# A change to a kernel

A Trainium2 kernel in Tile for eight cores. Each change is traced through the code before it is run; then its result is given, and at the end why.

## The inputs

From the reference program:

~~~python
kernel_name = 'mk_adaln_d1_jaxref_r4_0a29e5'
_drawn_inputs = setup_float32
def setup_float32(seed: int=0):
    np.random.seed(seed)
    _w = jnp.asarray
    def _L0_attn_setup():
        import jax, jax.numpy as jnp
        import numpy as np
        B, C, L = (64, 128, 1024)
        key = jax.random.key(0)
        x = jax.random.normal(key, (B, C, L), dtype=jnp.float32)
        return {'x': x}
    _L0_attn_in = _L0_attn_setup()
    def _L0_ffn_setup():
        import jax, jax.numpy as jnp
        import numpy as np
        D_MODEL = 1024
        D_FF = 2752
        key = jax.random.key(0)
        k1, k2, k3, k4 = jax.random.split(key, 4)
        x = jax.random.normal(k1, (2, 512, D_MODEL), dtype=jnp.float32)
        W_gate = jax.random.normal(k2, (D_FF, D_MODEL), dtype=jnp.float32) * D_MODEL ** (-0.5)
        W_up = jax.random.normal(k3, (D_FF, D_MODEL), dtype=jnp.float32) * D_MODEL ** (-0.5)
        W_down = jax.random.normal(k4, (D_MODEL, D_FF), dtype=jnp.float32) * D_FF ** (-0.5)
        return {'x': x, 'W_gate': W_gate, 'W_up': W_up, 'W_down': W_down}
    _L0_ffn_in = _L0_ffn_setup()
    _L0_c = _w((lambda *s: np.random.randn(*s).astype(np.float32) * 0.05)(2, 1024))
    _L0_wmod = _w((lambda *s: np.random.randn(*s).astype(np.float32) * 0.05)(1024, 6 * 1024) * 1024 ** (-0.5))
    _d = {'L0_attn_x': _L0_attn_in['x'], 'L0_ffn_W_gate': _L0_ffn_in['W_gate'], 'L0_ffn_W_up': _L0_ffn_in['W_up'], 'L0_ffn_W_down': _L0_ffn_in['W_down'], 'L0_c': _L0_c, 'L0_wmod': _L0_wmod}
    _x0 = _d['L0_attn_x']
    _d['L0_attn_x'] = jax.random.normal(jax.random.fold_in(jax.random.key(0), 1), (2, 2048, 1024), dtype=_x0.dtype)
    del _x0
    return _d
def setup_float32(seed=0):
    import zlib
    import numpy as np
    out = dict(_drawn_inputs(seed))
    spreads = {}
    factors = {}
    for name, (base, spread) in spreads.items():
        noise = np.random.default_rng([zlib.crc32(name.encode()), seed]).standard_normal(out[name].shape)
        drawn = base * np.exp(spread * noise) if base else spread * noise
        out[name] = jnp.asarray(drawn.astype(out[name].dtype))
    for name, factor in factors.items():
        out[name] = (out[name] * factor).astype(out[name].dtype)
    return out
def setup_inputs():
    return {k: jnp.asarray(v).astype(jnp.bfloat16) for k, v in setup_float32(0).items()}
~~~

## The kernel

This version passes the check below.

~~~python
import numpy as np
import concourse.bass as bass
import concourse.tile as tile
from concourse import mybir
from concourse.masks import make_identity
from concourse.replica_groups import get_cc_xor_peer_info
ALL = ("core_a", "core_b", "hbm")
BF = mybir.dt.bfloat16
F32 = mybir.dt.float32
ACTF = mybir.ActivationFunctionType
ALU = mybir.AluOpType
GROUPS = [list(range(8))]
NB = 8
NJ = 21
LEFT = 64
CHUNKS = [[0, 1, 2, 3, 4], [5, 6, 7, 8, 9], [10, 11, 12, 13, 14], [15, 16, 17, 18, 19, 20, 21]]
WDCH = [list(range(0, 11)), list(range(11, 22))]
def input_shard_spec():
    return {
        "L0_attn_x": (None, ALL, None),
        "L0_ffn_W_gate": (None, ALL),
        "L0_ffn_W_up": (None, ALL),
        "L0_ffn_W_down": (ALL, None),
    }
def kernel(tc, ins, outs):
    nc = tc.nc
    x_d = ins["L0_attn_x"]
    wg_d = ins["L0_ffn_W_gate"]
    wu_d = ins["L0_ffn_W_up"]
    wd_d = ins["L0_ffn_W_down"]
    c_d = ins["L0_c"]
    wm_d = ins["L0_wmod"]
    out = outs[0]
    sel_d = nc.inline_tensor(np.kron(np.eye(2), np.tile(np.eye(5), (8, 1))).astype(np.float32), name="sel_tab")
    hl_d = nc.inline_tensor(np.kron(np.eye(8), np.tile(np.eye(2), (2, 1))).astype(np.float32), name="hl_tab")
    big = tc.tile_pool(name="big", bufs=1)
    per = tc.tile_pool(name="per", bufs=1)
    wrk = tc.tile_pool(name="wrk", bufs=3)
    with big as big, per as per, wrk as wrk, tc.tile_pool(name="drp", bufs=1, space=bass.MemoryType.DRAM) as drp:
        A0 = 0
        B0 = 45056
        C0 = B0 + 47104
        D0 = C0 + 22528
        E0 = D0 + 5120
        F0 = E0 + 8192
        H20 = F0 + 11008
        X10 = H20 + 8192
        XK0 = X10 + 8192
        def tl(pool, shape, dt, name, **k):
            return pool.tile(shape, dt, name=name, **k)
        ch_cols = [sum(256 if j < NJ else 128 for j in ch) for ch in CHUNKS]
        ch_off = [A0, A0 + 20480, B0, B0 + 20480]
        V, SC, GP, PE = nc.vector, nc.scalar, nc.gpsimd, nc.tensor
        SC.preload_act_table_set("natural_log_exp_and_others")
        c_sb = tl(per, [16, 128], BF, "c_sb")
        SC.dma_start(c_sb[:], c_d[:, :].rearrange("b (k p) -> (b k) p", p=128))
        sel = tl(per, [80, 10], F32, "sel")
        hl = tl(per, [32, 16], F32, "hl")
        selb = tl(per, [80, 10], BF, "selb")
        SC.dma_start(sel[:], sel_d[:, :])
        SC.dma_start(hl[:], hl_d[:, :])
        pid = nc.sync.partition_id()
        xs = tl(big, [128, 4, 1024], BF, "xs", offset=B0)
        for i in (0, 2, 1, 3):
            nc.sync.dma_start(xs[:, i, :], x_d[i // 2, (i % 2) * 128:(i % 2 + 1) * 128, :])
        wm = [tl(big, [128, 8, 384], BF, f"wm{h}", offset=B0 + 8192 + 6144 * h) for h in range(2)]
        def load_wm(h):
            for u in range(2):
                nc.sync.dma_start(
                    wm[h][:, 4 * u:4 * u + 4, :],
                    wm_d[512 * u:512 * (u + 1), bass.ds(pid * 384 + 3072 * h, 384)].rearrange("(k p) c -> p k c", p=128))
        NE = 5
        wgu_e = [tl(big, [128, NE * 128], BF, f"w_e{u}", offset=D0 + 2560 * u) for u in range(2)]
        LN = NJ - 2 * NE
        LR = NJ - NE
        w_c1 = [tl(big, [128, NE * 4, 32], BF, f"w_c1{u}", offset=B0 + 1280 * u) for u in range(2)]
        w_lt = [tl(big, [128, LN * 4, 32], BF, f"w_lt{u}", offset=B0 + 20480 + 3072 * u) for u in range(2)]
        w_lf = [tl(big, [128, 2, 32], BF, f"w_lf{u}", offset=B0 + 20480 + 3072 * u + 2816) for u in range(2)]
        wd_e = tl(big, [128, 4, NE * 32], BF, "wd_e", offset=C0 + 12288)
        wd_r = tl(big, [128, 4, LR * 32], BF, "wd_r", offset=C0 + 12288 + 1280)
        wd_lf = tl(big, [64, 4, 32], BF, "wd_lf", offset=C0 + 12288 + 5376)
        def load_early(j0, j1):
            for w_sb, w_d in zip(wgu_e, (wg_d, wu_d)):
                v = w_d[0:NE * 128, :].rearrange("(p j) d -> p j d", j=NE)
                nc.sync.dma_start(w_sb[:, j0 * 128:j1 * 128].rearrange("p (j d) -> p j d", d=128), v[:, j0:j1, :])
        def load_squares(w_sb, w_d, j0, j1):
            v = w_d[NE * 128:NJ * 128, :].rearrange("(h r) d -> h r d", h=32)
            for i in range(4):
                nc.sync.dma_start(w_sb[32 * i:32 * i + 32], v[:, 4 * (j0 - NE):4 * (j1 - NE), 32 * i:32 * i + 32])
        def load_late():
            for w_sb, w_d in zip(w_c1, (wg_d, wu_d)):
                load_squares(w_sb, w_d, NE, 2 * NE)
            for w_sb, w_f, w_d in zip(w_lt, w_lf, (wg_d, wu_d)):
                load_squares(w_sb, w_d, 2 * NE, NJ)
                v = w_d[NJ * 128:2752, :].rearrange("(n h) d -> h n d", h=32)
                for i in range(4):
                    nc.sync.dma_start(w_f[32 * i:32 * i + 32], v[:, :, 32 * i:32 * i + 32])
            for i in range(4):
                for w_sb, o, n in ((wd_e, 0, NE * 32), (wd_r, NE * 128, LR * 32)):
                    nc.sync.dma_start(w_sb[32 * i:32 * i + 32], wd_d[:, o + n * i:o + n * (i + 1)].rearrange("(q a) f -> a q f", a=32))
            for i in range(2):
                nc.sync.dma_start(wd_lf[32 * i:32 * i + 32],
                                  wd_d[:, 2688 + 32 * i:2720 + 32 * i].rearrange("(q a) f -> a q f", a=32))
        load_wm(0)
        load_early(0, NE)
        load_wm(1)
        ident = tl(per, [128, 128], BF, "ident")
        make_identity(nc, ident[:])
        oh = tl(per, [128, 64], BF, "oh")
        V.memset(oh[:], 0.0)
        V.memset(oh[:, 31:32], 1.0)
        ones = tl(per, [128, 128], BF, "ones")
        V.memset(ones[:], 1.0 / 1024.0)
        epst = tl(per, [128, 1], F32, "epst")
        V.memset(epst[:], 1e-5)
        stage = [tl(big, [128, ch_cols[i]], BF, f"stage{i}", offset=F0 + 2560 * i) for i in range(4)]
        stage_d = [tl(per, [128, 11, 128], BF, f"stage_d{i}") for i in range(2)]
        V.memset(stage_d[1][:, 10, :], 0.0)
        x1T = tl(big, [128, NB, 512], BF, "x1T", offset=X10)
        h2 = tl(big, [128, NB, 512], BF, "h2", offset=H20)
        strow = tl(big, [128, 2, 256], BF, "strow", offset=B0 + 36864)
        K1 = tl(per, [128, 3, 8], F32, "K1")
        K2 = tl(per, [128, 3, 8], F32, "K2")
        K3 = tl(per, [128, 3, 8], F32, "K3")
        K4 = tl(per, [128, 3, 8], F32, "K4")
        GP.memset(K2[:, 2, :], 0.0)
        GP.memset(K3[:, 0, :], 0.0)
        def chunk_groups(alloc, evac, step=6):
            blocks = [(128 * (2 * j + u), wgu_e[u][:, j * 128:(j + 1) * 128]) for j in CHUNKS[0] for u in range(2)]
            def one(grp):
                pt = alloc([128, 1024], BF, "ptw")
                o0 = grp[0][0]
                for (o, src) in grp:
                    PE.transpose(pt[:, o - o0:o - o0 + 128], src, ident[:])
                e = grp[-1][0] + 128
                evac(stage[0][:, o0:e], pt[:, 0:e - o0])
            return [lambda g=blocks[n:n + step]: one(g) for n in range(0, len(blocks), step)]
        def turn_w(i):
            js = [j for j in CHUNKS[i] if j < NJ]
            src = w_c1 if i == 1 else w_lt
            o = js[0] - (NE if i == 1 else 2 * NE)
            dst = stage[i][:, 0:len(js) * 256].rearrange("p (j u h n) -> p j u n h", u=2, n=4, h=32)
            for u in range(2):
                for q in range(len(js)):
                    V.transpose(dst[:, q, u], src[u][:, 4 * (o + q):4 * (o + q) + 4, :])
            if len(js) < len(CHUNKS[i]):
                for u in range(2):
                    V.transpose(stage[i][:, len(js) * 256 + 64 * u:len(js) * 256 + 64 * u + 64],
                                w_lf[u][:].rearrange("p n d -> p (n d)"))
        def turn_wd(js):
            for j in js:
                if j < NE:
                    V.transpose(stage_d[j // 11][:, j % 11, :], wd_e[:].rearrange("p q (h j) -> p j q h", j=NE)[:, j])
                elif j < NJ:
                    V.transpose(stage_d[j // 11][:, j % 11, :],
                                wd_r[:].rearrange("p q (h j n) -> p j q h n", h=8, n=4)[:, j - NE])
                else:
                    V.transpose(stage_d[j // 11][0:LEFT, j % 11, :], wd_lf[:].rearrange("p q h -> p (q h)"))
        wgu = [None] * 4
        def send_chunk(i):
            wgu[i] = tl(big, [128, 8, ch_cols[i]], BF, f"wgu{i}", offset=ch_off[i])
            with tc.collective(replica_groups=GROUPS, shared_outs=[wgu[i][:]], sems=1, stream=f"w{i % 2}") as cc:
                inc = cc.remote_dma_broadcast_einops(wgu[i][:], stage[i][:], remote_sem=cc.sems[0], repeat="R p f -> S p R f")
                cc.wait_inc(cc.sems[0], inc, acquire=[wgu[i][:]])
        psA = tc.tile_pool(name="psA", bufs=1, space=bass.MemoryType.PSUM)
        ET = mybir.EngineType
        sched = tc.manual_schedule(engines={ET.PE, ET.DVE, ET.Activation})
        sched.__enter__()
        with psA as ps:
            def trt(shape, dt, name):
                return tl(ps, shape, dt, name, tag="tr", bufs=2)
            def rowt(name):
                return tl(ps, [128, 512], F32, name, tag="row", bufs=2)
            def xbt(name):
                return tl(ps, [128, 512], F32, name, tag="xb", bufs=4)
            z = tl(big, [128, 4, 1024], BF, "z", offset=B0 + 20480)
            mv = tl(per, [128, 4, 2], F32, "mv")
            rs = tl(per, [128, 4], F32, "rs")
            junk = tl(big, [128, 1024], BF, "junk", offset=C0 + 20480)
            nm = tl(per, [128, 2], F32, "nm")
            qaa = tl(big, [128, 2, 1024], BF, "qaa", offset=C0)
            qab = tl(big, [128, 2, 1024], BF, "qab", offset=C0 + 4096)
            qbb = tl(big, [128, 2, 1024], BF, "qbb", offset=C0 + 8192)
            st = [tl(per, [128, 2, 6], F32, f"st{i}") for i in range(4)]
            def bn(i, h):
                V.bn_stats(st[i][:, h, :], xs[:, i, 512 * h:512 * (h + 1)])
            def aggr(i):
                V.bn_aggr(mv[:, i, :], st[i][:].rearrange("p a b -> p (a b)"))
            def rstd(i, sc=1.0):
                SC.activation(rs[:, i:i + 1], mv[:, i, 1:2], ACTF.Ln, bias=epst[:], scale=sc)
                SC.activation(rs[:, i:i + 1], rs[:, i:i + 1], ACTF.Exp, scale=-0.5)
            def zap(i):
                V.tensor_scalar(z[:, i, :], xs[:, i, :], mv[:, i, 0:1], rs[:, i:i + 1], op0=ALU.subtract, op1=ALU.mult)
            sp = xbt("sp")
            seen = [0]
            def tsum(q, t, src):
                for g in range(4):
                    PE.matmul(sp[32 * g:32 * g + 32, 0:256], oh[:, 31 - q:63 - q], src[:, t, 256 * g:256 * (g + 1)],
                              start=(seen[0] == 0), stop=(seen[0] == 9), tile_position=(0, 32 * g), skip_group_check=True)
                seen[0] += 1
            cT = tl(per, [128, 16], F32, "cT")
            th = tl(per, [128, 16], F32, "th")
            scT = tl(per, [128, 2, 16], BF, "scT")
            ps_c = trt([128, 16], BF, "ps_c")
            PE.transpose(ps_c[:], c_sb[:], ident[0:16, 0:16])
            bn(0, 0)
            bn(0, 1)
            aggr(0)
            SC.activation(junk[:], xs[:, 2, :], ACTF.Copy, accum_out=nm[:, 0:1])
            rstd(0)
            SC.activation(th[:], ps_c[:], ACTF.Exp, scale=-1.0)
            bn(1, 0)
            V.tensor_scalar(nm[:, 1:2], nm[:, 0:1], -1.0 / 1024.0, None, op0=ALU.mult)
            V.tensor_scalar(mv[:, 2, 0:1], nm[:, 0:1], 1.0 / 1024.0, None, op0=ALU.mult)
            SC.activation(junk[:], xs[:, 2, :], ACTF.Square, bias=nm[:, 1:2], accum_out=mv[:, 2, 1:2])
            bn(1, 1)
            aggr(1)
            V.tensor_copy(cT[:], ps_c[:])
            GP.tensor_scalar(th[:], th[:], 1.0, None, op0=ALU.add)
            zap(0)
            V.reciprocal(th[:], th[:])
            GP.tensor_tensor(th[:], th[:], cT[:], op=ALU.mult)
            GP.tensor_copy(scT[:, 0, :], th[:])
            GP.tensor_tensor(scT[:, 1, :], th[:], scT[:, 0, :], op=ALU.subtract)
            rstd(2, 1.0 / 1024.0)
            rstd(1)
            bn(3, 0)
            zap(2)
            GP.tensor_tensor(qbb[:, 0, :], z[:, 2, :], z[:, 2, :], op=ALU.mult)
            bn(3, 1)
            aggr(3)
            zap(1)
            SC.activation(qaa[:, 0, :], z[:, 0, :], ACTF.Square)
            rstd(3)
            SC.activation(qaa[:, 1, :], z[:, 1, :], ACTF.Square)
            V.tensor_tensor(qab[:, 0, :], z[:, 0, :], z[:, 2, :], op=ALU.mult)
            zap(3)
            V.tensor_tensor(qab[:, 1, :], z[:, 1, :], z[:, 3, :], op=ALU.mult)
            SA, CA, GA = range(3)
            scv = scT[:].rearrange("p u (b k) -> p (u b) k", k=8)
            def mod_rows(h):
                pm = rowt(f"pm{h}")
                for k in range(8):
                    PE.matmul(pm[0:4, 0:384], scv[:, :, k], wm[h][:, k, :], start=(k == 0), stop=(k == 7))
                row = tl(per, [4, 384], F32, f"modrow{h}")
                SC.copy(row[:], pm[0:4, 0:384])
                G = tl(per, [32, 384], F32, f"modG{h}")
                with tc.collective(replica_groups=GROUPS, shared_outs=[G[:]], sems=1, stream=f"mod{h}") as cc:
                    inc = cc.remote_dma_broadcast_einops(G[:], row[:], remote_sem=cc.sems[0], repeat="R b f -> S (R b) f")
                    cc.wait_inc(cc.sems[0], inc, acquire=[G[:]])
                return G
            def mod_cols(h, G, alloc):
                pc = alloc(f"pc{h}")[:, 0:48].rearrange("p (j c) -> p j c", j=3)
                for j in range(3):
                    PE.matmul(pc[:, j, :], G[:, j * 128:(j + 1) * 128], hl[:], start=True, stop=True)
                m = tl(per, [128, 2, 3, 8], F32, f"mod{h}")
                for b in range(2):
                    V.tensor_copy(
                        m[:, b].rearrange("p c k -> p (c k)").rearrange("p (r j) -> p r j", j=3),
                        pc.rearrange("p j (r b) -> p b r j", b=2)[:, b])
                return m
            za, zb = z[:, 0:2, :], z[:, 2:4, :]
            warm = trt([128, 512], F32, "warm")
            for _ in range(44):
                PE.matmul(warm[:, 0:128], ident[:], ident[:], start=True, stop=True)
            QAA, QAB, QBB, QZA, QZB = range(5)
            tsum(QZA, 0, za)
            tsum(QZB, 0, zb)
            G0 = mod_rows(0)
            V.tensor_tensor(qbb[:, 1, :], z[:, 3, :], z[:, 3, :], op=ALU.mult)
            tsum(QAA, 0, qaa)
            tsum(QAB, 0, qab)
            tsum(QZA, 1, za)
            tsum(QAA, 1, qaa)
            tsum(QZB, 1, zb)
            tsum(QBB, 0, qbb)
            tsum(QAB, 1, qab)
            tsum(QBB, 1, qbb)
            SC.copy(strow[:, 0, :], sp[:, 0:256])
            V.tensor_tensor(strow[:, 1, :], sp[:, 0:256], strow[:, 0, :], op=ALU.subtract)
            stG = [tl(big, [80, 512], BF, f"stG{x}", offset=E0 + 1024 * x) for x in range(2)]
            with tc.collective(replica_groups=GROUPS, shared_outs=[q[:] for q in stG], sems=1, stream="stat") as cc:
                inc = 0
                for g in range(4):
                    inc += cc.remote_dma_broadcast_einops(
                        stG[g // 2][40 * (g % 2):40 * (g % 2) + 40, :], strow[32 * g:32 * g + 5].rearrange("p u f -> p (u f)"),
                        remote_sem=cc.sems[0], repeat="R q f -> S (R q) f")
                cc.wait_inc(cc.sems[0], inc, acquire=[q[:] for q in stG])
            w0 = [SC.copy, V.tensor_copy]
            for f in chunk_groups(lambda sh, dt, nm: tl(ps, sh, dt, nm, tag="xb", bufs=4), lambda d, q: w0.pop(0)(d, q), 8):
                f()
            V.tensor_copy(selb[:], sel[:])
            send_chunk(0)
            def clamp(eng, dst, src, shape):
                m = tl(wrk, shape, F32, "cl_m", tag="cl_m")
                s = tl(wrk, shape, F32, "cl_s", tag="cl_s")
                eng.scalar_tensor_tensor(m[:], src, -1.0, src, op0=ALU.mult, op1=ALU.max)
                eng.tensor_scalar(m[:], m[:], 0.25, None, op0=ALU.max)
                eng.tensor_scalar(s[:], src, 0.0, 2.0, op0=ALU.is_ge, op1=ALU.mult)
                eng.scalar_tensor_tensor(dst, s[:], -1.0, m[:], op0=ALU.add, op1=ALU.mult)
            NP = 4
            dg = tl(big, [128, 2, NB, 128], BF, "dg", offset=B0 + 8192)
            xb = [None] * NB
            def base_x(k):
                xb[k] = trt([128, 512], F32, f"xb{k}") if k in (2, 3) else (rowt if k in (4, 5) else xbt)(f"xb{k}")
                for i in range(4):
                    PE.matmul(xb[k][:, i * 128:(i + 1) * 128], xs[:, i, k * 128:(k + 1) * 128], ident[:], start=(i == 0), stop=False,
                              skip_group_check=True)
            def base_g(k):
                for b in range(2):
                    PE.matmul(xb[k][:, 256 * b:256 * (b + 1)], dg[:, b, k, :], hT[:, k, 256 * b:256 * (b + 1)], start=False,
                              stop=(k >= 6), skip_group_check=True)
            ptz = {}
            def z_tr(blk):
                pt = trt([128, 2, 512], BF, "ptz")
                for u in range(2):
                    for i in range(4):
                        PE.transpose(pt[:, u, i * 128:(i + 1) * 128], z[:, i, (blk + u) * 128:(blk + u + 1) * 128], ident[:])
                ptz[blk] = pt
            mod = mod_cols(0, G0, rowt)
            z_tr(6)
            z_tr(0)
            A1 = tl(per, [128, 2, 8], F32, "A1")
            V.tensor_scalar(A1[:], mod[:, :, CA, :], 1.0, None, op0=ALU.add)
            g1 = tl(per, [128, 2, 8], F32, "g1")
            gg = tl(per, [128, 2, 8], F32, "gg")
            clamp(V, g1[:], mod[:, :, GA, :], [128, 2, 8])
            V.tensor_scalar(gg[:], g1[:], 2.0, None, op0=ALU.mult)
            Aa, Ab, sa_, sb_ = A1[:, 0, :], A1[:, 1, :], mod[:, 0, SA, :], mod[:, 1, SA, :]
            GP.tensor_tensor(K1[:, 0, :], Aa, Aa, op=ALU.mult)
            GP.tensor_tensor(K1[:, 1, :], Aa, Ab, op=ALU.mult)
            GP.tensor_tensor(K1[:, 2, :], Ab, Ab, op=ALU.mult)
            GP.tensor_tensor(K2[:, 1, :], Aa, sb_, op=ALU.mult)
            GP.tensor_tensor(K3[:, 1, :], Ab, sa_, op=ALU.mult)
            hT = tl(big, [128, NB, 512], BF, "hT", offset=B0 + 28672)
            Dt = tl(big, [128, NB, 256], BF, "Dt", offset=C0 + 12288)
            def h_blocks(blk, eng, mid=None, pre=False):
                if blk not in ptz:
                    z_tr(blk)
                pt = ptz[blk]
                if pre:
                    mid()
                    mid = None
                for u in range(2):
                    k = blk + u
                    for b in range(2):
                        hs = slice(256 * b, 256 * b + 256)
                        if eng is SC:
                            SC.activation(hT[:, k, hs], pt[:, u, hs], ACTF.Identity,
                                          bias=mod[:, b, SA, k:k + 1], scale=A1[:, b, k:k + 1])
                        else:
                            V.tensor_scalar(hT[:, k, hs], pt[:, u, hs], A1[:, b, k:k + 1], mod[:, b, SA, k:k + 1],
                                            op0=ALU.mult, op1=ALU.add)
                    if u == 0 and mid is not None:
                        mid()
            def dmake(k):
                V.tensor_tensor(Dt[:, k, :], hT[:, k, 256:512], hT[:, k, 0:256], op=ALU.subtract)
            def dgmake(eng, k):
                for b in range(2):
                    eng.tensor_scalar(dg[:, b, k, :], ident[:], gg[:, b, k:k + 1], None, op0=ALU.mult)
            V.scalar_tensor_tensor(K2[:, 0, :], Aa, 2.0, sa_, op0=ALU.mult, op1=ALU.mult)
            V.scalar_tensor_tensor(K3[:, 2, :], Ab, 2.0, sb_, op0=ALU.mult, op1=ALU.mult)
            V.scalar_tensor_tensor(K4[:, 0, :], sa_, 2048.0, sa_, op0=ALU.mult, op1=ALU.mult)
            V.scalar_tensor_tensor(K4[:, 1, :], sa_, 2048.0, sb_, op0=ALU.mult, op1=ALU.mult)
            V.scalar_tensor_tensor(K4[:, 2, :], sb_, 2048.0, sb_, op0=ALU.mult, op1=ALU.mult)
            h_blocks(6, SC)
            h_blocks(0, V)
            G1 = mod_rows(1)
            for k in range(4):
                dgmake(GP, k)
            for k in (6, 7):
                GP.tensor_tensor(Dt[:, k, :], hT[:, k, 256:512], hT[:, k, 0:256], op=ALU.subtract)
            def dg1(b, k):
                V.tensor_scalar(dg[:, b, k, :], ident[:], gg[:, b, k:k + 1], None, op0=ALU.mult)
            ps_q = rowt("ps_q")[:, 0:40].rearrange("p (q k) -> p q k", k=8)
            E = tl(per, [128, 2, 2, 8], F32, "E")
            h_blocks(2, SC)
            for x in range(2):
                for w in range(2):
                    for u in range(2):
                        PE.matmul(ps_q[:, :, 4 * x + w:4 * x + w + 3:2].rearrange("p q i -> p i q"),
                                  stG[x][:, 256 * u + 128 * w:256 * u + 128 * w + 128], selb[:], start=(u == 0), stop=(u == 1))
            T = tl(per, [128, 3, 3, 8], F32, "T")
            S3 = tl(per, [128, 3, 8], F32, "S3")
            M = tl(per, [128, 2, 8], F32, "M")
            kap = tl(per, [128, 2, 8], F32, "kap")
            V.tensor_tensor(T[:, 0], ps_q[:, 0:3, :], K1[:], op=ALU.mult)
            for t, (q, K) in enumerate(((QZA, K2), (QZB, K3))):
                V.tensor_tensor(T[:, 1 + t], K[:], ps_q[:, q:q + 1, :].to_broadcast([128, 3, 8]), op=ALU.mult)
            V.tensor_tensor(T[:, 0], T[:, 0], K4[:], op=ALU.add)
            V.tensor_tensor(T[:, 1], T[:, 1], T[:, 2], op=ALU.add)
            dg1(0, 6)
            V.tensor_tensor(S3[:], T[:, 0], T[:, 1], op=ALU.add)
            dg1(1, 6)
            V.tensor_tensor(M[:], S3[:, 0:2, :], S3[:, 1:3, :], op=ALU.max)
            dg1(0, 7)
            V.tensor_tensor(E[:, 0], S3[:, 0:2, :], M[:], op=ALU.subtract)
            V.tensor_tensor(E[:, 1], S3[:, 1:3, :], M[:], op=ALU.subtract)
            h_blocks(4, SC, lambda: SC.activation(E[:], E[:], ACTF.Exp, scale=float(2048.0 ** -0.5)), True)
            for k in (0, 1):
                base_x(k)
                base_g(k)
            dg1(1, 7)
            for k in (6, 7, 2):
                base_x(k)
                base_g(k)
            dmake(0)
            dmake(1)
            V.tensor_tensor(M[:], E[:, 0], E[:, 1], op=ALU.add)
            dg1(0, 4)
            V.reciprocal(M[:], M[:])
            dg1(1, 4)
            base_x(4)
            base_g(4)
            V.tensor_tensor(M[:], M[:], g1[:], op=ALU.mult)
            dmake(2)
            V.tensor_tensor(kap[:, 0, :], E[:, 1, 0, :], M[:, 0, :], op=ALU.mult)
            V.scalar_tensor_tensor(kap[:, 1, :], E[:, 0, 1, :], -1.0, M[:, 1, :], op0=ALU.mult, op1=ALU.mult)
            dk = tl(big, [128, 2, 6, 128], BF, "dk", offset=C0)
            def kapmm(k):
                for b in range(2):
                    V.tensor_scalar(dk[:, b, k, :], ident[:], kap[:, b, k:k + 1], None, op0=ALU.mult)
                    PE.matmul(xb[k][:, 256 * b:256 * (b + 1)], dk[:, b, k, :], Dt[:, k, :], start=False, stop=True,
                              skip_group_check=True)
                SC.copy(x1T[:, k, :], xb[k][:])
            def stt(k):
                for b in range(2):
                    V.scalar_tensor_tensor(x1T[:, k, 256 * b:256 * (b + 1)], Dt[:, k, :], kap[:, b, k:k + 1],
                                           xb[k][:, 256 * b:256 * (b + 1)], op0=ALU.mult, op1=ALU.add)
            sqs = {k: tl(big, [128, 512], BF, f"sq{k}", offset=C0 + 4096 + 1024 * k) for k in range(8)}
            def square(eng, k):
                if eng is SC:
                    SC.activation(sqs[k][:], x1T[:, k, :], ACTF.Square)
                else:
                    eng.tensor_tensor(sqs[k][:], x1T[:, k, :], x1T[:, k, :], op=ALU.mult)
            ps_m = xbt("ps_m")
            ps_v = xbt("ps_v")
            sumn = [0, 0]
            def sums(w, k):
                PE.matmul((ps_m, ps_v)[w][:], ones[:], (x1T[:, k, :], sqs[k][:])[w], start=(sumn[w] == 0), stop=(sumn[w] == NB - 1))
                sumn[w] += 1
            kapmm(0)
            square(GP, 0)
            kapmm(1)
            square(GP, 1)
            dmake(3)
            for k in (5, 3):
                if k == 5:
                    dg1(0, 5)
                    dg1(1, 5)
                base_x(k)
                base_g(k)
            kapmm(2)
            square(GP, 2)
            kapmm(3)
            sums(0, 0)
            stt(6)
            dmake(4)
            sums(0, 1)
            kapmm(4)
            square(SC, 6)
            sums(0, 2)
            dmake(5)
            kapmm(5)
            stt(7)
            square(SC, 4)
            square(SC, 7)
            square(V, 3)
            square(V, 5)
            for w, k in ((1, 0), (0, 3), (0, 6), (0, 4), (1, 6), (1, 1), (0, 5), (0, 7), (1, 4), (1, 3), (1, 2), (1, 5), (1, 7)):
                sums(w, k)
            load_late()
            mean = tl(big, [128, 512], BF, "mean", offset=C0 + 18432)
            msq = tl(big, [128, 512], F32, "msq", offset=C0)
            rst = tl(big, [128, 512], BF, "rst", offset=C0 + 19456)
            SC.activation(msq[:], ps_m[:], ACTF.Square)
            SC.copy(mean[:], ps_m[:])
            V.tensor_tensor(h2[:, 0, :], x1T[:, 0, :], mean[:], op=ALU.subtract)
            V.tensor_tensor(msq[:], ps_v[:], msq[:], op=ALU.subtract)
            SC.activation(msq[:], msq[:], ACTF.Ln, bias=epst[:])
            SC.activation(rst[:], msq[:], ACTF.Exp, scale=-0.5)
            mod2 = mod_cols(1, G1, lambda n: trt([128, 512], F32, n))
            SB, CB, GB = range(3)
            A2 = tl(per, [128, 2, 8], F32, "A2")
            V.tensor_scalar(A2[:], mod2[:, :, CB, :], 1.0, None, op0=ALU.add)
            x1k = tl(big, [128, 4, 1024], BF, "x1k", offset=XK0)
            x1p = []
            for t in range(4):
                pt = tl(ps, [128, 1024], BF, f"ptx{t}", tag="xb", bufs=4)
                for blk in range(NB):
                    PE.transpose(pt[:, blk * 128:(blk + 1) * 128], x1T[:, blk, t * 128:(t + 1) * 128], ident[:])
                x1p.append(pt)
            idf = tl(per, [128, 128], F32, "idf")
            make_identity(nc, idf[:])
            g2 = tl(per, [128, 2, 8], F32, "g2")
            g2r = tl(per, [16, 128], F32, "g2r")
            gbd = drp.tile([2, 1024], F32, name="gbd")
            def xm(k):
                V.tensor_tensor(h2[:, k, :], x1T[:, k, :], mean[:], op=ALU.subtract)
            for k in range(1, 3):
                xm(k)
            for k in range(NB):
                V.tensor_tensor(h2[:, k, :], h2[:, k, :], rst[:], op=ALU.mult)
                V.tensor_scalar(h2[:, k, 0:256], h2[:, k, 0:256], A2[:, 0, k:k + 1], mod2[:, 0, SB, k:k + 1], op0=ALU.mult, op1=ALU.add)
                SC.activation(h2[:, k, 256:512], h2[:, k, 256:512], ACTF.Identity, bias=mod2[:, 1, SB, k:k + 1], scale=A2[:, 1, k:k + 1])
                if k + 3 < NB:
                    xm(k + 3)
            for t in range(4):
                (SC.copy, V.tensor_copy)[t % 2](x1k[:, t, :], x1p[t][:])
        psB = tc.tile_pool(name="psB", bufs=1, space=bass.MemoryType.PSUM, reuse_waits="tile")
        with psB as ps:
            def trb(shape, dt, name):
                return tl(ps, shape, dt, name, tag="tr", bufs=2)
            nmm = [0]
            first_tr = trb([128, 512], F32, "tr_first")
            first_m2 = tl(ps, [128, 512], F32, "m2_first", tag="m2", bufs=2)
            del first_tr, first_m2
            def mmt(name):
                n = nmm[0] % 6
                nmm[0] += 1
                if n < 4:
                    return tl(ps, [128, 512], F32, name, tag="m4", bufs=4)
                return tl(ps, [128, 512], F32, name, tag="m2", bufs=2)
            actvs = [tl(big, [128, 12, 512], BF, "actv0", offset=C0), tl(big, [128, 10, 512], BF, "actv1", offset=C0 + 12288)]
            def actv(j):
                return actvs[0][:, j, :] if j < 12 else actvs[1][:, j - 12, :]
            def wcol(j):
                for i, ch in enumerate(CHUNKS):
                    if j in ch:
                        return wgu[i], (j - ch[0]) * 256
            gb = tl(big, [128, 2, 1024], F32, "gb", offset=E0)
            def gate_rows():
                pgt = trb([16, 128], F32, "pgt")
                PE.matmul(pgt[:], g2[:].rearrange("p b k -> p (b k)"), idf[:], start=True, stop=True)
                V.tensor_copy(g2r[:], pgt[:])
                nc.sync.dma_start(gbd[:].rearrange("b (k p) -> (b k) p", p=128), g2r[:])
                for b in range(2):
                    nc.sync.dma_start(gb[:, b, :], gbd[b:b + 1, :].to_broadcast([128, 1024]))
            extra = {1: [lambda: turn_w(1), lambda: send_chunk(1)], 3: [lambda: turn_w(2), lambda: send_chunk(2)],
                     6: [lambda: turn_w(3), lambda: send_chunk(3)],
                     8: [lambda: turn_wd(range(0, 6))], 9: [lambda: turn_wd(range(6, 11))],
                     10: [lambda: turn_wd(range(11, 17))], 11: [lambda: turn_wd(range(17, 22))],
                     12: [lambda: clamp(V, g2[:], mod2[:, :, GB, :], [128, 2, 8])], 13: [gate_rows]}
            first = 2
            groups = [list(range(first))] + [[j] for j in range(first, NJ)]
            for grp in groups:
                pg = {}
                for j in grp:
                    pg[j] = (mmt("pg"), mmt("pu"))
                for r in range(NB):
                    for j in grp:
                        wt, o = wcol(j)
                        PE.matmul(pg[j][0][:], wt[:, r, o:o + 128], h2[:, r, :], start=(r == 0), stop=(r == 7))
                        PE.matmul(pg[j][1][:], wt[:, r, o + 128:o + 256], h2[:, r, :], start=(r == 0), stop=(r == 7))
                for j in grp:
                    sg = tl(wrk, [128, 512], BF, "sg", tag="t512", bufs=5)
                    SC.activation(sg[:], pg[j][0][:], ACTF.Silu)
                    V.tensor_tensor(actv(j), pg[j][1][:], sg[:], op=ALU.mult)
                for f in extra.get(grp[-1], ()):
                    f()
            V.memset(actv(21)[64:128], 0.0)
            wt, o = wcol(21)
            pl = mmt("pl")
            for r in range(NB):
                PE.matmul(pl[:], wt[:, r, o:o + 128], h2[:, r, :], start=(r == 0), stop=(r == 7))
            sg = tl(wrk, [128, 512], BF, "sg", tag="t512", bufs=5)
            up = tl(wrk, [64, 512], BF, "up", tag="up", bufs=1)
            SC.activation(sg[0:64, :], pl[0:64, :], ACTF.Silu)
            SC.copy(up[:], pl[64:128, :])
            V.tensor_tensor(actv(21)[0:64], up[:], sg[0:64, :], op=ALU.mult)
            wd = [tl(big, [128, 8, 11, 128], BF, f"wd{i}", offset=A0 + 22528 * i) for i in range(2)]
            with tc.collective(replica_groups=GROUPS, shared_outs=[wd[0][:], wd[1][:]], sems=2, stream="wd") as cc:
                incs = []
                for i in range(2):
                    incs.append(cc.remote_dma_broadcast_einops(
                        wd[i][:].rearrange("p r a b -> p r (a b)"), stage_d[i][:].rearrange("p a b -> p (a b)"),
                        remote_sem=cc.sems[i], repeat="R p f -> S p R f"))
                for i in range(2):
                    cc.wait_inc(cc.sems[i], incs[i], acquire=[wd[i][:]])
            pieces = [(t, h * 512, 512) for t in range(4) for h in range(2)]
            pieces = pieces[:-1] + [(3, 512, 256), (3, 768, 256)]
            obs = []
            off = 0
            for t, d0_, w in pieces:
                b = t // 2
                ds = slice(d0_, d0_ + w)
                po = mmt("po")
                for j in range(22):
                    PE.matmul(po[:, 0:w], actv(j)[:, t * 128:(t + 1) * 128],
                              wd[j // 11][:, d0_ // 128:(d0_ + w) // 128, j % 11, :], start=(j == 0), stop=(j == 21))
                ob = tl(big, [128, w], BF, f"ob{len(obs)}", offset=F0 + off)
                off += 2 * w
                tmp = tl(wrk, [128, 512], BF, "tmp", tag="t512", bufs=5)
                V.tensor_tensor(tmp[:, 0:w], po[:, 0:w], gb[:, b, ds], op=ALU.mult)
                V.tensor_tensor(ob[:], tmp[:, 0:w], x1k[:, t, ds], op=ALU.add)
                obs.append(ob)
            sched.__exit__(None, None, None)
            rec_off = [B0 + 7168 * i for i in range(6)] + [H20, X10, X10 + 3584]
            recs = [tl(big, [128, 7, w], BF, f"rec{i}", offset=rec_off[i]) for i, (_, _, w) in enumerate(pieces)]
            with tc.collective(replica_groups=GROUPS, shared_outs=[q[:] for q in recs], sems=len(recs), stream="out") as cc:
                for arm in tc.SwitchCoreId(engines=[ET.Pool, ET.SP], n=128):
                    rank = arm.logical % 8
                    chip = arm.logical - rank
                    if rank:
                        peer = get_cc_xor_peer_info(arm.logical, rank)
                        for i, ob in enumerate(obs):
                            cc.remote_dma(recs[i][:, rank - 1, :], ob[:], remote_sem=cc.sems[i], pid=peer.peer_pid,
                                          routing_id=peer.peer_routing_id, dma_engine_mask=peer.peer_dma_mask)
                    else:
                        cc.wait_entry_barrier(synchronizes=[])
                        inc = sum(get_cc_xor_peer_info(chip + q, q).peer_dma_mask.bit_count() for q in range(1, 8))
                        for i, (t, d0_, w) in enumerate(pieces):
                            ov = out[t // 2].rearrange("(r t p) d -> t p r d", r=8, t=2)[t % 2][:, :, d0_:d0_ + w]
                            cc.wait_inc(cc.sems[i], inc, acquire=[recs[i][:]])
                            nc.sync.dma_start(ov[:, 0, :], obs[i][:])
                            nc.sync.dma_start(ov[:, 1:8, :], recs[i][:])
~~~

## The check

Each version is built for the chip and then run in the instruction-level simulator with its race detector on. The run must end, and the outputs must be finite and agree with the reference within bounds. A version can fail by a data race, a semaphore race, a deadlock, NaN or inf, wrong values, a read of memory that it has not written, or a refusal by the build. The simulator fills memory that was never written with NaN and refuses most reads of bytes that still belong to an earlier tile. Tile gives a tile its slot at its first write; tiles of one tag take their slots in the order in which the code first writes them, while other ready work may be reordered; a deadlock over slots is found when the kernel is built.

## Change 1, to the kernel above

~~~diff
--- before.py
+++ after.py
@@ -73,9 +73,9 @@
         wgu_e = [tl(big, [128, NE * 128], BF, f"w_e{u}", offset=D0 + 2560 * u) for u in range(2)]
         LN = NJ - 2 * NE
         LR = NJ - NE
-        w_c1 = [tl(big, [128, NE * 4, 32], BF, f"w_c1{u}", offset=B0 + 1280 * u) for u in range(2)]
-        w_lt = [tl(big, [128, LN * 4, 32], BF, f"w_lt{u}", offset=B0 + 20480 + 3072 * u) for u in range(2)]
-        w_lf = [tl(big, [128, 2, 32], BF, f"w_lf{u}", offset=B0 + 20480 + 3072 * u + 2816) for u in range(2)]
+        w_c1 = [tl(big, [128, NE * 4, 32], BF, f"w_c1{u}", offset=B0 + 20480 + 1280 * u) for u in range(2)]
+        w_lt = [tl(big, [128, LN * 4, 32], BF, f"w_lt{u}", offset=B0 + 23040 + 2816 * u) for u in range(2)]
+        w_lf = [tl(big, [128, 2, 32], BF, f"w_lf{u}", offset=B0 + 8192 + 128 * u) for u in range(2)]
         wd_e = tl(big, [128, 4, NE * 32], BF, "wd_e", offset=C0 + 12288)
         wd_r = tl(big, [128, 4, LR * 32], BF, "wd_r", offset=C0 + 12288 + 1280)
         wd_lf = tl(big, [64, 4, 32], BF, "wd_lf", offset=C0 + 12288 + 5376)
@@ -111,6 +111,8 @@
         V.memset(oh[:, 31:32], 1.0)
         ones = tl(per, [128, 128], BF, "ones")
         V.memset(ones[:], 1.0 / 1024.0)
+        cst = tl(per, [128, 128], BF, "cst")
+        V.memset(cst[:], 1.0 / 32.0)
         epst = tl(per, [128, 1], F32, "epst")
         V.memset(epst[:], 1e-5)
         stage = [tl(big, [128, ch_cols[i]], BF, f"stage{i}", offset=F0 + 2560 * i) for i in range(4)]
@@ -433,12 +435,14 @@
                     SC.activation(sqs[k][:], x1T[:, k, :], ACTF.Square)
                 else:
                     eng.tensor_tensor(sqs[k][:], x1T[:, k, :], x1T[:, k, :], op=ALU.mult)
-            ps_m = xbt("ps_m")
-            ps_v = xbt("ps_v")
-            sumn = [0, 0]
+            ps_s = xbt("ps_s")
+            sumn = [0]
             def sums(w, k):
-                PE.matmul((ps_m, ps_v)[w][:], ones[:], (x1T[:, k, :], sqs[k][:])[w], start=(sumn[w] == 0), stop=(sumn[w] == NB - 1))
-                sumn[w] += 1
+                src = (x1T[:, k, :], sqs[k][:])[w]
+                for g in range(4):
+                    PE.matmul(ps_s[32 * g:32 * g + 32, 128 * w:128 * w + 128], ones[:, 0:32], src[:, 128 * g:128 * g + 128],
+                              start=(sumn[0] == 0), stop=(sumn[0] == 2 * NB - 1), tile_position=(0, 32 * g), skip_group_check=True)
+                sumn[0] += 1
             kapmm(0)
             square(GP, 0)
             kapmm(1)
@@ -471,14 +475,24 @@
                 sums(w, k)
             load_late()
             mean = tl(big, [128, 512], BF, "mean", offset=C0 + 18432)
-            msq = tl(big, [128, 512], F32, "msq", offset=C0)
             rst = tl(big, [128, 512], BF, "rst", offset=C0 + 19456)
-            SC.activation(msq[:], ps_m[:], ACTF.Square)
-            SC.copy(mean[:], ps_m[:])
+            msq = tl(per, [128, 128], F32, "msq")
+            sml = tl(per, [128, 2, 128], BF, "sml")
+            ps_b = [xbt(f"ps_b{i}") for i in range(2)]
+            def spread(i):
+                for g in range(4):
+                    PE.matmul(ps_b[i][:, 128 * g:128 * g + 128], cst[32 * g:32 * g + 32, :], sml[32 * g:32 * g + 32, i, :],
+                              start=True, stop=True, tile_position=(32 * g, 0))
+            SC.activation(msq[:], ps_s[:, 0:128], ACTF.Square)
+            V.tensor_copy(sml[:, 0, :], ps_s[:, 0:128])
+            spread(0)
+            V.tensor_tensor(msq[:], ps_s[:, 128:256], msq[:], op=ALU.subtract)
+            SC.activation(msq[:], msq[:], ACTF.Ln, bias=epst[:])
+            SC.activation(sml[:, 1, :], msq[:], ACTF.Exp, scale=-0.5)
+            SC.copy(mean[:], ps_b[0][:])
+            spread(1)
             V.tensor_tensor(h2[:, 0, :], x1T[:, 0, :], mean[:], op=ALU.subtract)
-            V.tensor_tensor(msq[:], ps_v[:], msq[:], op=ALU.subtract)
-            SC.activation(msq[:], msq[:], ACTF.Ln, bias=epst[:])
-            SC.activation(rst[:], msq[:], ACTF.Exp, scale=-0.5)
+            SC.copy(rst[:], ps_b[1][:])
             mod2 = mod_cols(1, G1, lambda n: trt([128, 512], F32, n))
             SB, CB, GB = range(3)
             A2 = tl(per, [128, 2, 8], F32, "A2")
@@ -536,11 +550,13 @@
                 nc.sync.dma_start(gbd[:].rearrange("b (k p) -> (b k) p", p=128), g2r[:])
                 for b in range(2):
                     nc.sync.dma_start(gb[:, b, :], gbd[b:b + 1, :].to_broadcast([128, 1024]))
-            extra = {1: [lambda: turn_w(1), lambda: send_chunk(1)], 3: [lambda: turn_w(2), lambda: send_chunk(2)],
+            extra = {3: [lambda: turn_w(2), lambda: send_chunk(2)],
                      6: [lambda: turn_w(3), lambda: send_chunk(3)],
                      8: [lambda: turn_wd(range(0, 6))], 9: [lambda: turn_wd(range(6, 11))],
                      10: [lambda: turn_wd(range(11, 17))], 11: [lambda: turn_wd(range(17, 22))],
                      12: [lambda: clamp(V, g2[:], mod2[:, :, GB, :], [128, 2, 8])], 13: [gate_rows]}
+            turn_w(1)
+            send_chunk(1)
             first = 2
             groups = [list(range(first))] + [[j] for j in range(first, NJ)]
             for grp in groups:
~~~

### Trace

1. The hunks in order.
- `w_c1` moves from B0 to B0+20480. `w_lt` moves to B0+23040 with pitch 2816. `w_lf` moves to B0+8192+128u.
- A new `cst` [128,128] BF in `per` is set to 1/32.
- `ps_m` and `ps_v` (tag `xb`) become one `ps_s`. `sums` becomes four column-tiled matmuls, 32 partitions by 128 columns each.
- `msq` shrinks to [128,128] in `per`, and a new `sml` [128,2,128] BF appears. Two new `xb` tiles `ps_b0` and `ps_b1` are filled by `spread`, with `tile_position=(32 * g, 0)`. `mean` and `rst` are copied from them.
- `turn_w(1)` and `send_chunk(1)` leave `extra[1]` and run before the groups.

2. Byte ranges. `w_c1` is 5*4*32*2 = 1280 B, so the two cover B0+20480..23040. `w_lt` is 11*4*32*2 = 2816 B, so the two cover B0+23040..28672. Together they are exactly `z` (B0+20480, 8192 B). The last readers of `z` are `zap`'s followers, `tsum` and `z_tr`; all precede `load_late()` in the code. `hT` starts at B0+28672 and is untouched. No overlap remains among the three.

3. `w_lf` takes B0+8192..8448, formerly `wm0` and then `dg` (4096 B). The last `dg` read is in `base_g`, the final call being k = 3, before `load_late()`. But `wgu[2]` covers B0..B0+20480 and so contains `w_lf`. Does `send_chunk(2)`, after group 3, precede the reads of `w_lf` in `turn_w(3)`, after group 6? In code order, yes. A slot is given at first write and the release depends on all accessors, so the first write of `wgu[2]` would have to wait for `turn_w(3)` on DVE. Between them DVE does the multiplies of j = 4, 5, 6. j = 4 uses `wgu[0]`; j = 5 and 6 use `wgu[1]`. `wgu[2]` is first needed at j = 10. No cycle follows: the broadcast is merely late, provided the builder counts the later read among the accessors. This is a possible fault, not a certain one.

4. `turn_w(1)` earlier. It reads `w_c1`, filled by `load_squares`, and writes `stage[1]` (F0+2560, 2560 B). `wgu[1]` is A0+20480..40960, disjoint from `wgu[0]` at A0..20480. j = 5 reads it after `send_chunk(1)`. The move closes.

5. `cst`: written by `V.memset` before any read. `msq`, `sml` and `cst` add 512+512+256 B, a small growth, so the sum is skipped.

6. `sums`. The first call (0,0) has `sumn[0] == 0` for all four g, since the increment is after the loop. Each g writes its own quadrant 32g..32g+31, and start clears the bits of the bank in that quadrant. The first w = 1 call has start False onto columns 128..255, whose bits are clear, so it overwrites. Does it clear the w = 0 sums? No, it has no start. Calls count 3 + 13 = 16: eight with w = 0 (k = 0,1,2,3,6,4,5,7) and eight with w = 1 (k = 0,6,1,4,3,2,5,7). Stop falls on the sixteenth, (1,7). The w = 0 columns never see a stop, but stop has no effect on the data and the group check is skipped. The four positions differ only in column tile, all of row tile 0, and the Trainium skill's PSUM page allows different column tiles into one bank. K = 128, M = 32, N = 128 are legal.

7. Values. Row 32g+m, column n of `ps_s` is the mean (w = 0) or mean square (w = 1) of token 128g+n, repeated on 32 rows. `Square`, the subtraction, `Ln` with `epst`, and `Exp` at -0.5 give the reciprocal deviation. `V.tensor_tensor(msq[:], ps_s[:, 128:256], msq[:], ...)` has one PSUM input. `spread` sums 32 equal values times 1/32, which restores the value on 128 partitions. The arithmetic is right.

8. Slots of `xb`, four of them. First writes run `sp`, two `ptw`, `xb0`, `xb1`, `xb6`, `xb7`, `ps_s`, `ps_b0`, `ps_b1`, `ptx0..3`. `ps_s` follows `xb0`, which `kapmm(0)` copies out. `ps_b0` follows `xb1`; `ps_b1` follows `xb6`, freed by `stt(6)`; `ptx0` follows `xb7`, freed by `stt(7)`. `ptx1` waits for `ps_s`, `ptx2` for the `mean` copy, `ptx3` for the `rst` copy. ACT runs Exp before the `mean` copy, and PE runs `spread(0)`, then `spread(1)`; each needs only earlier work. No cycle.

9. `spread` on the array. `ps_b[i]` is [128,512] F32: 2048 B, one bank. For g = 0 the operands sit on partitions 0..31, row tile 0; for g = 1 on 32..63, row tile 32; for g = 3 on 96..127, row tile 96. All four write the same 128 partitions, at columns 0..127, 128..255, 256..383 and 384..511 of that one bank. Do start flags harm one another? Each clears bits only, and nothing accumulates.

10. Does anything keep these four apart in time? They are consecutive in the PE stream, without a wait between g and g+1. Their row groups differ, so the array may run them together; the Trainium skill's tensor-engine page gives starts about 4 ns apart for such tiles, while 128 columns take at least 53 ns. Completion in program order does not prevent simultaneous writes. The PSUM page says different row tiles cannot access one bank at the same time, and that two such writes into one bank × quadrant raise the collision error at four or more fp32 columns per matmul. Here there are 128 columns and all four quadrants. Tile orders two TensorE instructions by queue order only, explicitly not enough across row tiles; a PSUM tile of its own for each row tile would separate them. The conflict is open, in `spread(0)` and again in `spread(1)`.

11. Is this shape already elsewhere in the kernel? `tsum` varies only the column position, `mod_cols` uses `hl` from partition 0, and `ps_c` uses partitions 0..15. The row-tiled writes into a shared bank are new.

12. Weighing. The `w_lf` overlap probably costs only delay. The row-tile writes in `spread` meet in one bank on every schedule, since PE order is fixed and nothing separates them. The values would otherwise be right, so the forecast is a PSUM bank conflict reported as a data race.

Verdict before the run: it fails with a data race (chance of passing: 13 in 100).

### Result

The version failed with a data race.

~~~text
concourse.bass_interp.WorkerRaceCondition: Worker process crashed during simulation: 1 (exit code 1), 2 (exit code 1), 3 (exit code 1), 4 (exit code 1), 5 (exit code 1), 6 (exit code 1), 7 (exit code 1), 8 (exit code 1)
Worker 1 raised bass_rust.PsumBankConflict: PSUM bank conflict (core 0): PE WRITE(ps_b0_728) and the earlier PE WRITE(ps_b0_728) both use PSUM bank 0, partitions 0-31, and nothing orders them: the earlier instruction is PE instruction #555 and engine PE is only synchronized with PE instructions through #553. PSUM collision: two Tensor Engine matmuls from different row tiles (stationary operands at SBUF partitions 0 and 32, tiling mode 32x128) write the same PSUM bank quadrant (partitions 0-127 and 0-127) without ordering. The PE array runs different row tiles of one tiling mode concurrently; o [cut]
Prior Instruction I-732 :  PE Matmult wait:S[DVE_88]>=93 out=[dt.float32@ps_b0_728_set:[[512, 128], [1, 128]]] in=[dt.bfloat16@sml_727_set:[[256, 32], [1, 128]], dt.bfloat16@cst_149_set:[[128, 32], [1, 128]]] start_tensor_calc=True stop_tensor_calc=True tile_size=(32, 128) tile_position=(0, 0) ldweights=False  layer=timed_kernel
Current Instruction I-733 :  PE Matmult out=[dt.float32@ps_b0_728_set+128:[[512, 128], [1, 128]]] in=[dt.bfloat16@sml_727_set+8192:[[256, 32], [1, 128]], dt.bfloat16@cst_149_set+4096:[[128, 32], [1, 128]]] start_tensor_calc=True stop_tensor_calc=True tile_size=(32, 128) tile_position=(32, 0) ldweights=False  layer=timed_kernel
Prior Instruction Traceback:
File "kernel.py", line 488, in kernel
spread(0)
File "kernel.py", line 484, in spread
PE.matmul(ps_b[i][:, 128 * g:128 * g + 128], cst[32 * g:32 * g + 32, :], sml[32 * g:32 * g + 32, i, :],
~~~

## Trying a fix

Step 10 found this fault. The two instructions are g = 0 and g = 1 of spread(0): I-732 at tile_position (0, 0) and I-733 at (32, 0), both writing all 128 partitions of ps_b0 in bank 0. spread(1) repeats it on ps_b1.

~~~diff
--- before.py
+++ after.py
@@ -112,6 +112,8 @@
         ones = tl(per, [128, 128], BF, "ones")
         V.memset(ones[:], 1.0 / 1024.0)
-        cst = tl(per, [128, 128], BF, "cst")
-        V.memset(cst[:], 1.0 / 32.0)
+        cst = tl(per, [128, 4, 128], BF, "cst")
+        V.memset(cst[:], 0.0)
+        for g in range(4):
+            V.memset(cst[32 * g:32 * g + 32, g, :], 1.0 / 32.0)
         epst = tl(per, [128, 1], F32, "epst")
         V.memset(epst[:], 1e-5)
@@ -482,6 +484,5 @@
             def spread(i):
                 for g in range(4):
-                    PE.matmul(ps_b[i][:, 128 * g:128 * g + 128], cst[32 * g:32 * g + 32, :], sml[32 * g:32 * g + 32, i, :],
-                              start=True, stop=True, tile_position=(32 * g, 0))
+                    PE.matmul(ps_b[i][:, 128 * g:128 * g + 128], cst[:, g, :], sml[:, i, :], start=True, stop=True)
             SC.activation(msq[:], ps_s[:, 0:128], ACTF.Square)
             V.tensor_copy(sml[:, 0, :], ps_s[:, 0:128])
~~~

Each spread matmul now contracts all 128 partitions; cst[:, g, :] is zero outside quadrant g, so the values stay and no separate row tiles remain. Both sml halves are fully written before use. cst grows by 768 B in per, with room left by a rough total. The hidden risk is w_lf inside wgu[2]: its broadcast must wait for turn_w(3), but the build already accepted that order and no cycle appears. Chance of passing: 85 in 100.

The patched version passed the check.

The pass confirms that `spread` without `tile_position` raises no bank conflict and gives values within bounds; the patched version was not run on a chip. The patch cures the fault: no row tiles are left to order. It keeps the whole change and gives up 768 B per partition and the possible overlap of the four small contractions. Both `spread` calls are mended, and the code shows no other place to mend.

## Why change 1 failed

The deciding rule is in the Trainium skill's PSUM page: two different row tiles of one tiling mode may not write one bank and quadrant at the same time, and software must order them. Before the change, `ps_m` and `ps_v` were summed with the whole of `ones[:]`, a contraction over all 128 partitions, so no row tiles existed there.

A chip would be harmed: the page reports error 1004 at four or more fp32 columns per matmul, and here there are 128.

The trace in hindsight. The forecast was right, and for the real cause: step 10 decided it, with step 9 supplying the row tiles and step 11 that no earlier code had them.

Step 3 left open whether `wgu[2]` waits for `w_lf`. It does: Tile keeps the first writes of overlapping placed tiles in program order, and each waits for the last use of the tiles written earlier on its bytes. The patched version keeps that overlap and passed.

To carry over. When a change gives TensorE matmuls different row tiles, that is, contractions over part of the array that start at different ones of partitions 0, 32, 64 and 96, check whether two such row tiles of one tiling mode write one PSUM bank and quadrant without a wait or an explicit drain between them; disjoint columns and queue order do not separate them.
